# A change to a kernel

A Trainium2 kernel in raw Bass. Each change is traced through the code before it is run; then its result is given, and at the end why.

## The inputs

From the reference program:

~~~python
kernel_name = 'mk_gnn_resnorm_d4_gnn_r16_a645b5'
~~~

The reference program's inputs, by name, type and shape:

~~~text
x: float32 [3125, 64]
src: int32 [100000]
dst: int32 [100000]
edge_attr_4: float32 [100000, 4]
edge_type_9: int32 [100000]
node_vec: float32 [3125]
L0_gnn_Wq: float32 [64, 64]
L0_gnn_bq: float32 [64]
L0_gnn_Wk: float32 [64, 64]
L0_gnn_bk: float32 [64]
L0_gnn_Wv: float32 [64, 64]
L0_gnn_bv: float32 [64]
L0_gnn_Wo: float32 [64, 64]
L0_gnn_bo: float32 [64]
L0_gnn_Wf: float32 [64, 64]
L0_gnn_bf: float32 [64]
L0_gnn_gamma: float32 [64]
L0_gnn_beta: float32 [64]
L1_gnn_W: float32 [64, 64]
L1_gnn_We: float32 [3, 64]
L1_gnn_be: float32 [64]
L1_gnn_Wpre: float32 [192, 64]
L1_gnn_bpre: float32 [64]
L1_gnn_Wpost: float32 [832, 64]
L1_gnn_bpost: float32 [64]
L1_gnn_Wih: float32 [64, 192]
L1_gnn_bih: float32 [192]
L1_gnn_Whh: float32 [64, 192]
L1_gnn_bhh: float32 [192]
L2_gnn_W1a: float32 [64, 128]
L2_gnn_b1a: float32 [128]
L2_gnn_W1b: float32 [128, 128]
L2_gnn_b1b: float32 [128]
L2_gnn_W2a: float32 [128, 128]
L2_gnn_b2a: float32 [128]
L2_gnn_W2b: float32 [128, 128]
L2_gnn_b2b: float32 [128]
L2_gnn_Wlin: float32 [128, 64]
L2_gnn_blin: float32 [64]
L3_gnn_weights: float32 [3, 18, 64, 64]
L3_gnn_biases: float32 [3, 18, 64]
~~~

## The kernel

This version passes the check below. Parts that the changes do not touch are left out, as marked.

~~~python
from contextlib import ExitStack, nullcontext
import concourse.bass as bass
from concourse import mybir
F32 = mybir.dt.float32
BF16 = mybir.dt.bfloat16
I32 = mybir.dt.int32
I16 = mybir.dt.int16
U8 = mybir.dt.uint8
ALU = mybir.AluOpType
ACT = mybir.ActivationFunctionType
X_AXIS = mybir.AxisListType.X
P = 128
N, E, C, R = 3125, 100000, 64, 9
NB = 25
NP = NB * P
NV = N // NB
HEADS, HD = 4, 16
SLOTS = 16
REC = 6
EP, EW = 80, 1250
ROW = 125
NROW = E // ROW
NSTAGE = 2
STEPS = 6400
SP_ = STEPS // P
HI = 25
GW = 512
DIGITS = (0, 3, 8, 11, 16, 19, 22)
BINS = 64
BIG = 1.0e30
EPS = 1e-5
KV = 2 * C + 3
LREC = 8 * SLOTS
GBUF = SLOTS * KV
OWN = 3 * C + 3
GROUPS = [list(range(g, min(g + 4, NB))) for g in range(0, NB, 4)]
PARTS = [(0, 17), (17, 25)]
PAIRS = [list(range(g, min(g + 2, NB))) for g in range(0, NB, 2)]
def build(nc, a, out):
    dram = lambda name, shape, dt=F32: nc.dram_tensor(name, shape, dt, kind="Internal").ap()
# ... lines 41 to 56 left out
    with ExitStack() as ctx:
        sb = lambda name, shape, dt=F32: ctx.enter_context(nc.sbuf_tensor(name, shape, dt))
        sem = lambda name: ctx.enter_context(nc.semaphore(name))
        arena = sb("arena", [P, 26600])
        def at(off, parts, *shape, dt=F32):
            n = 1
            for s in shape:
                n *= s
            v = arena[0:parts, off:off + n]
            if dt != F32:
                v = v.bitcast(dt)
            if len(shape) == 2:
                v = v.rearrange("p (a b) -> p a b", b=shape[1])
            if len(shape) == 3:
                v = v.rearrange("p (a b c) -> p a b c", b=shape[1], c=shape[2])
            return v
# ... lines 73 to 88 left out
        G = [at(0, P, SLOTS, KV), at(GBUF, P, SLOTS, KV)]
# ... lines 90 to 125 left out
        T1 = sb("T1", [P, NP])
# ... lines 127 to 141 left out
        identB = sb("identB", [P, P], BF16)
        masks = [sb(f"mask{u}", [P, SLOTS])[:] for u in range(2)]
        lin = [sb(f"lin{u}", [P, 8, SLOTS]) for u in range(2)]
        row_of = [lin[u][:, 0].bitcast(I32) for u in range(2)]
        ewm, relation, neg, pos = ([lin[u][:, k] for u in range(2)] for k in (1, 2, 3, 4))
        eam = [lin[u][:, 5:8].rearrange("p k s -> p (k s)").rearrange("p (s k) -> p s k", k=3) for u in range(2)]
        eaT = [sb(f"eaT{u}", [3 * SLOTS, P])[:] for u in range(2)]
        Wslots = sb("Wslots", [3 * SLOTS, SLOTS, C])
        WeR = sb("WeR", [C, SLOTS, 3])
        score = [sb(f"score{u}", [P, SLOTS, HEADS]) for u in range(2)]
        expd = [sb(f"expd{u}", [P, SLOTS, HEADS]) for u in range(2)]
        red = sb("red", [P, 2 * C + 4])
        rel_hot = sb("rel_hot", [P, SLOTS, R])
        rel_sum = sb("rel_sum", [P, R])
        relF = sb("relF", [P, R])
        oh_lo = sb("oh_lo", [ROW, 2, 4, P], BF16)
        oh_hi = sb("oh_hi", [ROW, 2, 4, NB * R], BF16)
        part = sb("hist_part", [ROW, NROW])[:]
        code = sb("hist_code", [ROW, NROW])[:]
        htyp = at(22650, ROW, NROW, dt=I32)
        zerosb = sb("zerosb", [P, GW], BF16)
        edge_sums = sb("edge_sums", [P, 3, NB])
        ident = sb("ident", [P, P])
        nodeI = sb("nodeI", [P, NB], I32)
        nodeF = sb("nodeF", [P, NB])
        slotI = sb("slotI", [P, SLOTS], I32)
        slotF = sb("slotF", [P, SLOTS])
        relI = sb("relI", [P, R], I32)
        laneI = sb("laneI", [P, P], I16)
        codeI = sb("codeI", [P, NB * R], I16)
        gI = sb("gI", [P, SP_], I32)
        gF = sb("gF", [P, SP_])
        triU = sb("triU", [P, P])
        binI = sb("binI", [P, BINS + 1], I32)
# ... lines 176 to 218 left out
        tp = ctx.enter_context(nc.psum_tensor("tp", [P, 2, 512], F32))
        mm = ctx.enter_context(nc.psum_tensor("mm", [P, 2, 512], F32))
        l3 = ctx.enter_context(nc.psum_tensor("l3", [P, 3, 512], F32))
        hist = ctx.enter_context(nc.psum_tensor("hist", [P, 512], F32))
# ... lines 223 to 245 left out
        hist_in, hist_oh, hist_mm, hist_done, hist_out = (
            sem(n) for n in ("hist_in", "hist_oh", "hist_mm", "hist_done", "hist_out"))
# ... lines 248 to 279 left out
            def __init__(self, name, windows):
                if windows:
                    self.win_ready = sem(name + "_win_ready")
                    self.rec_landed = [sem(f"{name}_rec_landed{u}") for u in range(2)]
                    self.rec_used = sem(name + "_rec_used")
                self.rows_landed = [sem(f"{name}_rows_landed{u}") for u in range(2)]
                self.free = sem(name + "_free")
        LOOP0, LOOP1, LOOP2, LOOP3 = (Gather(f"loop{n}", n != 1) for n in range(4))
        block = ctx.enter_context(nc.Block())
        NCONST = 13
        NW = 42
        TP_H1 = 8 * len(GROUPS)
        MM_MLP = [1 + k * len(GROUPS) + 3 * len(PAIRS) for k in (3, 5)]
# ... lines 293 to 303 left out
        WMAX = 64 * (NB - 1) + 32 + SLOTS
# ... lines 305 to 317 left out
        S = lambda k: small[:, k, :]
        SI = lambda k: smallI[:, k, :]
        def bc(ap2, n):
            return ap2.unsqueeze(2).to_broadcast([ap2.shape[0], ap2.shape[1], n])
        def bm(ap2, n):
            return ap2.unsqueeze(1).to_broadcast([ap2.shape[0], n, ap2.shape[1]])
        @block.sync
        def _(sp):
# ... lines 326 to 328 left out
            dst_rows = a["dst"].rearrange("(p n) -> p n", p=EP)
            dma(dst_next[0:EP - 1], dst_rows[1:, 0:1], allow_slow_non_contiguous=True).then_inc(edges_in, 16)
            dma(dst_next[EP - 1:], dst_rows[EP - 1:, EW - 1:]).then_inc(edges_in, 16)
            dma(src_sb, a["src"].rearrange("(p n) -> p n", p=EP)).then_inc(edges_in, 16)
# ... lines 333 to 339 left out
            with sp.If(flag > 0):
                with sp.Fori(0, EP // 2) as i:
                    for u in range(2):
                        sp.wait_ge(chunk_used, 2 * i + u + 1)
                        dma(chunk[u], dst_rows[bass.ds(2 * i + u, 1)].to_broadcast([P, EW])).then_inc(chunk_in[u], 16)
                sp.wait_ge(counts_done, 1)
                dma(ptr_tab.rearrange("(p b) -> p b", b=NB), S(START_)).then_inc(ptr_set, 16)
# ... lines 347 to 353 left out
            sp.wait_ge(tmin_out, 16)
            dma(tminB, row(tmin_tab).to_broadcast([P, NROW])).then_inc(tmin_in, 16)
            sp.wait_ge(rec_built, 1)
            dma(rec_tab[0:E, :].rearrange("(p n) c -> p n c", p=EP), rec_sb).then_inc(rec_out, 16)
# ... lines 358 to 363 left out
            sp.wait_ge(plan_done, RANKS)
            dma(hsrc, a["src"].rearrange("(p n) -> p n", p=ROW)).then_inc(hist_in, 16)
            dma(htyp, a["edge_type_9"].rearrange("(p n) -> p n", p=ROW)).then_inc(hist_in, 16)
            sp.wait_ge(plan_done, CODES)
            dma(kv_rows[:, :, 2 * C:], codes[:]).then_inc(codes_out, 16)
# ... lines 369 to 383 left out
            def lin_rows(i, u):
                return lin_tab[u][bass.ds(i, 1)].rearrange("a p n -> (a p) n")
            def load_index(i, u):
                dma(lin[u][:, 0], lin_rows(i, u)[:, 0:SLOTS]).then_inc(index_in[u], 16)
            def load_attrs(i, u):
                dma(lin[u][:, 1:].rearrange("p k s -> p (k s)"), lin_rows(i, u)[:, SLOTS:]).then_inc(attrs_in[u], 16)
            pairs = sp.value_load(totI[0:1, 0:1], min_val=HI + 1, max_val=STEPS // 2 - 8)
            for u in range(2):
                sp.wait_ge(lin_out[u], 16 * (pairs + 1))
            for u in range(2):
                load_index(0, u)
                load_attrs(0, u)
            sp.wait_ge(at_out, 16 * (NB + 1))
            def load_step(i, u):
                sp.wait_ge(index_used, 2 * i + u + 1)
                load_index(i + 1, u)
                sp.wait_ge(hmin_ready, 2 * i + u + 2)
                load_attrs(i + 1, u)
            with sp.Fori(0, HI) as i:
                sp.wait_ge(pack_split, i + 1)
                dma(pack_sb, at_pack[bass.ds(i, 1)].rearrange("a p n -> (a p) n")).then_inc(pack_in, 16)
                for u in range(2):
                    load_step(i, u)
# ... lines 407 to 421 left out
        def _(pool):
# ... lines 423 to 426 left out
            pool.iota(laneI[:], pattern=[[1, P]], base=0, channel_multiplier=0,
                      allow_small_or_imprecise_dtypes=True).then_inc(consts, 1)
            pool.iota(codeI[:], pattern=[[1, NB * R]], base=0, channel_multiplier=0,
                      allow_small_or_imprecise_dtypes=True).then_inc(consts, 1)
            pool.memset(ident[:], 0.0)
            pool.memset(ones[:], 1.0).then_inc(consts, 1)
# ... lines 433 to 448 left out
            def gather(dst, table, index):
                return pool.indirect_dma_start(dst, None, table, offs(ap=index, axis=0))
            def scatter(table, index, src, **kw):
                return pool.indirect_dma_start(table, offs(ap=index, axis=0), src, None, **kw)
            pool.wait_ge(unsorted_known, 1)
            flag = pool.value_load(unsorted[0:1, 0:1], min_val=0, max_val=1)
            with pool.If(flag > 0):
# ... lines 456 to 460 left out
                with pool.Fori(0, EW) as i:
# ... lines 462 to 465 left out
                    pool.sem_inc(pool_steps, 1)
                    scatter(ptr_rows, ptr_i, next_f[0:EP], bounds_check=NP - 1, oob_is_err=False).then_inc(sort_out, 16)
                    scatter(sorted_dst, pos_i, colD).then_inc(sort_out, 16)
                    scatter(sorted_rec, pos_i, recC).then_inc(sort_out, 16)
# ... lines 470 to 474 left out
            pool.iota(colI, pattern=[[1, GW]], base=0, channel_multiplier=0,
                      allow_small_or_imprecise_dtypes=True).then_inc(col_ready, 1)
            pool.wait_ge(w_spread, 1)
            pool.affine_select(out=Wslots[:], in_=Wslots[:], compare_op=ALU.is_ge, fill=0.0, base=0,
# ... lines 479 to 488 left out
            def gather_loop(L, buf, table):
# ... lines 490 to 492 left out
                with pool.Fori(0, pairs) as i:
                    for u in range(2):
# ... lines 495 to 499 left out
                        for s in range(SLOTS):
# ... lines 501 to 506 left out
                            with (pool.If(left >= s + 1) if s else nullcontext()):
                                gather(buf[u][:, s], table, rec[u][:, s, 0:1]).then_inc(L.rows_landed[u], 16)
                pool.wait_ge(L.rec_landed[0], 16 * (pairs + 1))
                pool.sem_inc(pool_steps, 1)
            pool.wait_ge(steps_in, 16)
# ... lines 512 to 541 left out
            for b in range(NB):
                pool.wait_ge(final_done, 1 + sum(hi <= b for _, hi in PARTS))
                scatter(out, infoR[:, b, 0:1], sumL3[:, b], bounds_check=N - 1, oob_is_err=False).then_inc(
                    final_out, 16)
            pool.wait_ge(final_out, 16 * NB)
        @block.tensor
        def _(pe):
            ring = {"tp": 0, "mm": 0}
            def transpose_group(aps):
                k = ring["tp"]
                if k >= 2:
                    pe.wait_ge(tp_evac, k - 1)
                for j, ap in enumerate(aps):
                    last = pe.transpose(tp[0:ap.shape[1], k % 2, j * P:(j + 1) * P], ap, ident[:])
                last.then_inc(tp_full, 1)
                ring["tp"] = k + 1
            def transpose_all(src, w=None):
                for g in GROUPS:
                    transpose_group([src(b) for b in g])
                pe.wait_ge(tp_evac, ring["tp"])
            def product_group(parts):
                k = ring["mm"]
                if k >= 2:
                    pe.wait_ge(mm_evac, k - 1)
                for rows, cols, terms in parts:
                    for t, (l, r) in enumerate(terms):
                        last = pe.matmul(mm[0:rows, k % 2, cols[0]:cols[1]], l, r,
                                         start=(t == 0), stop=(t == len(terms) - 1))
                last.then_inc(mm_full, 1)
                ring["mm"] = k + 1
            cols = lambda b: slice(b * P, (b + 1) * P)
            pe.wait_ge(consts, NCONST)
            pe.wait_ge(descents_found, 1)
            pe.matmul(l3[:, 2, 0:2], ones[0:EP, :], descents, start=True, stop=True).then_inc(descents_summed, 1)
            pe.wait_ge(unsorted_known, 1)
            flag = pe.value_load(unsorted[0:1, 0:1], min_val=0, max_val=1)
            with pe.If(flag > 0):
                with pe.Fori(0, EW) as i:
                    pe.wait_ge(column_ready, i + 1)
                    pe.matmul(l3[:, 2, 0:P], colF.to_broadcast([P, P]), ident[:], start=True, stop=True).then_inc(
                        column_spread, 1)
            pe.wait_ge(consts, NCONST)
# ... lines 584 to 595 left out
            pe.wait_ge(plan_done, STARTS)
            pe.matmul(l3[0:P - 1, 1, 0:1], ident[:, 1:P], S(START_)[:, 0:1], start=True, stop=True).then_inc(
                plan_sums, 1)
            pe.wait_ge(plan_done, BINNED)
            pe.matmul(l3[:, 2, 0:BINS], triU[:], own_bin[:], start=True, stop=False)
            pe.matmul(l3[:, 2, 0:BINS], ones[:], reach[:, 1:], start=False, stop=True).then_inc(plan_sums, 1)
            pe.wait_ge(plan_done, MAXIMA)
            pe.transpose(l3[0:NB, 0, 0:P], S(BLKMAX_), ident[:]).then_inc(plan_sums, 1)
            pe.wait_ge(plan_done, ROUNDS)
            pe.matmul(l3[:, 1, 0:NB], bcast[:, 0], triI[:], start=True, stop=True)
            pe.matmul(l3[:, 1, NB:2 * NB], bcast[:, 0], triE[:], start=True, stop=True)
            pe.matmul(l3[:, 1, 2 * NB:3 * NB], bcast[:, 1], ident[0:NB, 0:NB], start=True, stop=True).then_inc(
                plan_sums, 1)
            def clear_counts():
                pe.matmul(l3[:, 0, :], zerosb[:, 0:P], zerosb[:], start=True, stop=True)
            def count_slots(hot):
                for j in range(4):
                    last = pe.matmul(l3[:, 0, :], identB[:], hot[:, j], start=False, stop=True, skip_group_check=True)
                return last
            def transpose_counts(done):
                pe.wait_ge(at_ready, done)
                pe.wait_ge(a_copied, done)
                for c in range(GW // P):
                    last = pe.transpose(tp[:, 0, c * P:(c + 1) * P], packed[:, c * P:(c + 1) * P], ident[:])
                last.then_inc(at_full, 1)
            pe.wait_ge(tp_evac, ring["tp"])
            pe.wait_ge(mm_evac, ring["mm"])
            pe.wait_ge(steps_in, 16)
            pe.wait_ge(oh_ready, 1)
            clear_counts()
            pe.drain().then_inc(at_full, 1)
            pairs = pe.value_load(totI[0:1, 0:1], min_val=HI + 1, max_val=STEPS // 2 - 8)
            with pe.Fori(0, pairs) as i:
                for u in range(2):
                    word = pe.value_load(stepW[0:1, bass.ds(2 * i + u, 1)], min_val=0, max_val=WMAX)
                    new = word & 32
                    pe.wait_ge(ohA_ready, 2 * i + u + 1)
                    count_slots(onehotA).then_inc(ohA_summed, 1)
                    with pe.If(new > 0):
                        pe.wait_ge(a_copied, finished(word))
                        clear_counts()
                    for q in range(3):
                        pe.wait_ge(oh_ready, 6 * i + 3 * u + q + 2)
                        count_slots(onehot[:, (u + q) % 2]).then_inc(oh_summed, 1)
                    with pe.If(new > 0):
                        transpose_counts(finished(word))
            pe.wait_ge(ohA_ready, 2 * pairs + 1)
            count_slots(onehotA).then_inc(ohA_summed, 1)
            transpose_counts(NB)
            pe.wait_ge(at_ready, NB + 1)
            pe.wait_ge(sums_done, WV)
            transpose_all(lambda b: sR[:, b])
            pe.wait_ge(ones_back, 1)
            for g in GROUPS:
                product_group([(P, (C * j, C * (j + 1)), [(T1[0:C + 1, cols(b)], Wo[:])])
                               for j, b in enumerate(g)])
            pe.wait_ge(x_done, X1)
            transpose_all(lambda b: x1R[:, b])
            for g in GROUPS:
                product_group([(C, (0, P * len(g)), [(W1[:], T2[0:C, g[0] * P:(g[-1] + 1) * P])])])
            pe.wait_ge(mm_evac, ring["mm"])
            for pair in PAIRS:
                product_group([(P, (4 * C * j, 4 * C * j + 3 * C), [(T1[0:C + 1, cols(b)], Wabm[:])])
                               for j, b in enumerate(pair)])
            def step1(i, u, with_hist):
                pe.wait_ge(attrs_in[u], 16 * (i + 1))
                pe.matmul(tp[0:3 * SLOTS, u, 0:P], eam[u].rearrange("p s k -> p (s k)"), ident[:],
                          start=True, stop=True).then_inc(attrsT_full, 1)
                pe.wait_ge(attrsT_ready, 2 * i + u + 1)
                pe.wait_ge(h_ready, 2 * i + u + 1)
                for j in range(2):
                    last = pe.matmul(mm[:, j, :], eaT[u], Wslots[:, 8 * j:8 * j + 8].rearrange("p s c -> p (s c)"),
                                     start=True, stop=True)
                last.then_inc(edge_terms, 1)
                for q in range(4 if with_hist else 0):
                    pe.wait_ge(hist_oh, 8 * i + 4 * u + q + 2)
                    for j in range(4):
                        last = pe.matmul(hist[:, 0:NB * R], oh_lo[:, q % 2, j], oh_hi[:, q % 2, j],
                                         start=False, stop=True, skip_group_check=True)
                    last.then_inc(hist_mm, 1)
            pe.wait_ge(mm_evac, ring["mm"])
            pe.wait_ge(w_diag, 1)
            pe.wait_ge(hist_oh, 1)
            pe.matmul(hist[:, 0:NB * R], zerosb[:, 0:P], zerosb[:, 0:NB * R], start=True, stop=True)
            pairs = pe.value_load(totI[0:1, 0:1], min_val=HI + 1, max_val=STEPS // 2 - 8)
            with pe.Fori(0, HI) as i:
                for u in range(2):
                    step1(i, u, True)
            with pe.Fori(HI, pairs) as i:
                for u in range(2):
                    step1(i, u, False)
            pe.wait_ge(edges_counted, 1)
            pe.matmul(l3[:, 2, 0:1], ones[:], totF[:, 0:1], start=True, stop=True).then_inc(edges_known, 1)
            pe.wait_ge(sums_done, AGG)
            for h in range(2):
                for g in GROUPS:
                    transpose_group([agg[:, b, 2 * h:2 * h + 2].rearrange("p a c -> p (a c)") for b in g])
            pe.wait_ge(tp_evac, ring["tp"])
            for g in GROUPS:
# ... lines 695 to 708 left out
            def mlp(Wa, Wb, src, rows):
                transpose_all(src)
                for g in GROUPS:
                    product_group([(P, (0, P * len(g)), [(Wa[:], T1[0:rows, g[0] * P:(g[-1] + 1) * P])])])
                first = ring["mm"] - len(GROUPS)
                for n, g in enumerate(GROUPS):
                    pe.wait_ge(mm_evac, first + n + 1)
                    product_group([(P, (0, P * len(g)), [(Wb[:], T2[:, g[0] * P:(g[-1] + 1) * P])])])
                pe.wait_ge(mm_evac, ring["mm"])
            def conv(c, parts):
# ... lines 719 to 721 left out
                with pe.Fori(0, 5) as i:
                    for k in range(5):
                        pe.wait_ge(at_in[k], 16 * (i + 5 * c + 1))
                        pe.wait_ge(conv_evac, 5 * i + (k + 25 * c + 1))
                        for t in range(NB):
                            last = pe.matmul(conv_banks[k][:, 0:w], atL[k][:, cols(t)],
                                             parts[:, t].rearrange("p k c -> p (k c)"),
                                             start=(t == 0), stop=(t == NB - 1))
                        last.then_inc(conv_full, 1)
            pe.wait_ge(x_done, X2)
            big = pe.value_load(totI[0:1, 2:3], min_val=0, max_val=1)
# ... lines 733 to 745 left out
            for b in range(NB):
# ... lines 747 to 749 left out
                for j in range(3):
                    last = pe.matmul(rel_banks[b % 2][j][:, 0:6 * C], T1[0:C + 1, cols(b)],
                                     Wrel[:, 6 * j:6 * j + 6].rearrange("k r n -> k (r n)"), start=True, stop=True)
                last.then_inc(l3_full, 1)
        @block.scalar
        def _(act):
            row = lambda v: v.rearrange("(a n) -> a n", a=1)
            ring = {"tp": 0, "mm": 0, "q": 0}
            def copy_transposed(dst, n, width):
                k = ring["tp"]
                act.wait_ge(tp_full, k + 1)
                act.activation(dst, tp[0:width, k % 2, 0:n], ACT.Copy).then_inc(tp_evac, 1)
                ring["tp"] = k + 1
            def copy_all(dst, width):
                for g in GROUPS:
                    copy_transposed(dst[0:width, g[0] * P:(g[-1] + 1) * P], P * len(g), width)
            def asked():
                act.wait_ge(act_q, ring["q"] + 1)
                ring["q"] += 1
            n = 0
            def w(dst, src):
                nonlocal n
                act.dma_start(dst, src).then_inc(w_in, 16)
                n += 1
# ... lines 774 to 806 left out
            def copy_counts(done):
                act.wait_ge(at_full, done)
                act.activation(packed, l3[:, 0, :], ACT.Copy).then_inc(a_copied, 1)
            def copy_tiles(done):
                act.wait_ge(at_out, 16 * done)
                act.wait_ge(at_full, done + 1)
                act.activation(atS, tp[:, 0, :], ACT.Copy).then_inc(at_ready, 1)
# ... lines 814 to 817 left out
            with act.Fori(0, pairs) as i:
                for u in range(2):
# ... lines 820 to 831 left out
                    for j in range(0, 4, 2):
# ... lines 833 to 839 left out
                        if j == 0:
                            act.drain()
                    last.then_inc(ohA_ready, 1)
                    with act.If(new > 0):
                        copy_tiles(finished(word))
            act.wait_ge(ohA_summed, 2 * pairs + 1)
            copy_counts(NB)
            copy_tiles(NB)
            copy_all(T1, C)
            def std(lo=0, hi=NB):
                asked()
                act.activation(S(STD_)[:, lo:hi], S(VAR_)[:, lo:hi], ACT.Sqrt, bias=epsb[:], scale=1.0 / C).then_inc(
                    act_r, 1)
# ... lines 853 to 856 left out
            def unpack(i):
                act.wait_ge(pack_split, i + 2)
                act.wait_ge(at_stored, 16 * (i + 1))
                sums = lambda k: edge_sums[:, k, bass.ds(i, 1)]
                act.activation(a_un3[:, 0], digits_of(even_sb)[:, 0:3], ACT.Copy, accum_out=sums(0))
                act.activation(a_un3[:, 1], digits_of(odd_sb)[:, 0:3], ACT.Copy, accum_out=sums(1))
                act.activation(a_un[:, 6 * GW:], digits_of(top_sb)[:, 0], ACT.Copy, accum_out=sums(2))
                act.drain().then_inc(pack_cast, 1)
                act.dma_start(at_tab[bass.ds(i, 1)].rearrange("a p n -> (a p) n"), a_un).then_inc(at_stored, 16)
            def step1(i, u, with_unpack):
                if True:
                    act.wait_ge(attrsT_full, 2 * i + u + 1)
                    act.activation(eaT[u], tp[0:3 * SLOTS, u, 0:P], ACT.Copy).then_inc(attrsT_ready, 1)
                    act.wait_ge(h_ready, 2 * i + u + 2)
                    act.activation(hh[u][:, :, C:2 * C], hh[u][:, :, 0:C], ACT.Square)
                    for dst, bias in ((hmax[u], neg[u]), (hmin[u], pos[u])):
                        for s in range(SLOTS):
                            last = act.activation(dst[:, s], hh[u][:, s, 0:C], ACT.Identity, bias=bias[:, s:s + 1])
                    last.then_inc(hmin_ready, 1)
                if with_unpack:
                    unpack(i)
# ... lines 878 to 896 left out
            for first in (True, False):
                copy_all(T1, C if first else P)
                for layer in range(2):
                    for g in GROUPS:
# ... lines 901 to 903 left out
                        act.activation((T2 if layer == 0 else hT)[:, g[0] * P:g[0] * P + n], mm[:, k % 2, 0:n], ACT.Relu,
                                       bias=bcol[:, (0 if first else 2) + layer:(0 if first else 2) + layer + 1]).then_inc(
                                           mm_evac, 1)
                if first:
# ... lines 908 to 912 left out
            for lo, hi, b in ((lo, hi, b) for lo, hi in PARTS for b in range(lo, hi)):
# ... lines 914 to 916 left out
                for k in range(6):
                    r = 12 + k
                    last = act.activation(prodL3[b % 2][:, r * C:(r + 1) * C], rel_banks[b % 2][2][:, k * C:(k + 1) * C],
                                          ACT.Copy, scale=cntR[:, b].rearrange("p a r -> p (a r)")[:, r:r + 1])
                last.then_inc(l3_usedA, 1)
                if b == hi - 1:
                    std(lo, hi)
        @block.vector
        def _(dve):
# ... lines 926 to 928 left out
            def mm_take(fn):
                k = ring["mm"]
                dve.wait_ge(mm_full, k + 1)
                fn(mm[:, k % 2]).then_inc(mm_evac, 1)
                ring["mm"] = k + 1
            def ask(ins):
                ins.then_inc(act_q, 1)
                ring["q"] += 1
                dve.wait_ge(act_r, ring["q"])
# ... lines 938 to 961 left out
            def build_records():
                dve.tensor_copy(rec_sb[:, :, 0], src_sb)
                dve.tensor_copy(rec_sb[:, :, 5], typ_sb)
                dve.tensor_copy(rec_sb[:, :, 1:5], attr_sb.bitcast(I32))
                d()
# ... lines 967 to 990 left out
                def load_column(i):
                    dve.tensor_copy(colD, dst_sb[:, bass.ds(i, 1)])
                    dve.tensor_copy(colF[0:EP], dst_sb[:, bass.ds(i, 1)])
                    dve.tensor_copy(recC.unsqueeze(1), rec_sb[:, bass.ds(i, 1), :])
                    d().then_inc(column_ready, 1)
# ... lines 996 to 1022 left out
            d().then_inc(dst_final, 1)
            dve.tensor_copy(tmin_small, dst_sb[:, 0:EW:ROW]).then_inc(tmin_cast, 1)
            with dve.If(flag < 1):
                build_records()
# ... lines 1027 to 1056 left out
            dve.tensor_copy(edgeB[:].rearrange("p a c -> p (a c)"), mm[:, ring["mm"] % 2, 0:4 * C])
            dve.tensor_copy(Wslots[:], bm(mm[0:3 * SLOTS, ring["mm"] % 2, 5 * C:6 * C], SLOTS)).then_inc(w_spread, 1)
            ts(lsum[:, 1:2], mm[:, ring["mm"] % 2, 4 * C:4 * C + 1], 1.0 / N, None, op0=ALU.mult).then_inc(mm_evac, 1)
            ring["mm"] += 1
# ... lines 1061 to 1067 left out
            d()
            stt(out=S(START_), in0=S(K_), scalar=float(ROW), in1=S(CNT_), op0=ALU.mult, op1=ALU.add).then_inc(plan_done, 1)
            dve.memset(S(DEG_), 0.0)
            tt(earlier, bc(binF[:, 0:NB], NB), bm(binF[:, 0:NB], NB), ALU.is_gt)
# ... lines 1072 to 1117 left out
            d()
            stt(out=SI(3), in0=SI(4), scalar=float(NB), in1=SI(2), op0=ALU.mult, op1=ALU.add).then_inc(plan_done, 1)
            d()
            dve.tensor_copy(codes[:, :, 2], SI(3))
# ... lines 1122 to 1188 left out
            ts(tabF[:, 1], tabF[:, 1], 0.0, float(SLOTS), op0=ALU.max, op1=ALU.min)
            stt(out=tabF[:, 0], in0=tabF[:, 2], scalar=32.0, in1=tabF[:, 0], op0=ALU.mult, op1=ALU.add)
            d()
            tt(tabI[:], tabF[:, 0], tabF[:, 1], ALU.add)
            d().then_inc(plan_done, 1)
            dve.wait_ge(rec_out, 32)
            for u in range(2):
                dve.memset(G[u], 0.0)
            dve.wait_ge(hist_in, 32)
            ts(hsrc_q, hsrc, 5243.0, None, op0=ALU.mult)
            d()
            ts(hsrc_q, hsrc_q, 17, None, op0=ALU.logical_shift_right)
            d()
            dve.tensor_copy(part, hsrc_q)
            d()
            stt(out=code, in0=part, scalar=-float(NB), in1=hsrc, op0=ALU.mult, op1=ALU.add)
            d()
            stt(out=code, in0=code, scalar=float(R), in1=htyp, op0=ALU.mult, op1=ALU.add)
            d().then_inc(hist_oh, 1)
            dve.memset(onehotA, 0.0)
            dve.wait_ge(info_in, 16)
            dve.tensor_copy(S(PTR_), infoR[:, :, 1])
            dve.tensor_copy(S(END_), infoR[:, :, 2])
            d()
            tt(S(DEGR_), S(END_), S(PTR_), ALU.subtract)
            d()
            dve.tensor_copy(S(REM_), S(DEGR_))
            dve.memset(accV, 0.0)
            d()
            landed = [dve.alloc_register(f"rows_expected{u}") for u in range(2)]
            before = dve.alloc_register("word_before")
            word = [dve.alloc_register(f"word{u}") for u in range(2)]
            ahead = [dve.alloc_register(f"word_ahead{u}") for u in range(2)]
            block_in = lambda reg: nc.s_assert_within(dve.snap(reg) >> 6, 0, NB - 1)
            def load_word(reg, g):
                w = dve.value_load(stepW[0:1, bass.ds(g, 1)], min_val=0, max_val=WMAX)
                dve.reg_mov(reg, dve.snap(w))
            def expect_rows(u):
                left = dve.snap(word[u]) & 31
                dve.reg_add(landed[u], landed[u], dve.snap(left * 16))
            def wait_rows(L, u):
                dve.wait_ge(L.rows_landed[u], dve.snap(landed[u]))
            def prepare_step(g, u):
                load_word(ahead[u], g + 2)
                expect_rows(u)
            def end_step(u):
                dve.reg_mov(before, word[u])
                dve.reg_mov(word[u], ahead[u])
            def begin_loop(L, windows=True):
                dve.reg_mov(before, 0)
                for u in range(2):
                    dve.reg_mov(landed[u], 0)
                    load_word(word[u], u)
                    if windows:
                        next_window(L, u, block_in(word[u]))
                prepare_step(0, 0)
                if windows:
                    d().then_inc(L.rec_used, 1)
                d().then_inc(L.free, 2)
            def next_window(L, u, blk):
                p_ = small[:, PTR_, bass.ds(blk, 1)]
                ts(win[u][:], p_, float(E), None, op0=ALU.min)
                d()
                tt(p_, p_, small[:, PER_, bass.ds(blk, 1)], ALU.add)
                d().then_inc(L.win_ready, 1)
            def step_head(L, i, u):
                blk = block_in(word[u])
                dve.wait_ge(L.rec_landed[u], 16 * (i + 1))
                next_window(L, u, block_in(ahead[u]))
                r_ = small[:, REM_, bass.ds(blk, 1)]
                stt(out=masks[u], in0=slotF[:], scalar=r_, in1=slotOK[:, bass.ds(blk, 1), :].rearrange("p a s -> p (a s)"),
                    op0=ALU.is_lt, op1=ALU.mult)
                d()
                tt(r_, r_, small[:, PER_, bass.ds(blk, 1)], ALU.subtract)
                return blk
            def reset_loop():
                dve.tensor_copy(S(PTR_), infoR[:, :, 1])
                dve.tensor_copy(S(REM_), S(DEGR_))
            dve.wait_ge(steps_in, 16)
            dve.wait_ge(own_in, 16)
            begin_loop(LOOP0)
            for u in range(2):
                d().then_inc(lin_out[u], 16)
            dve.wait_ge(steps_in, 16)
            dve.wait_ge(col_ready, 1)
            d().then_inc(oh_summed, 2)
            d().then_inc(ohA_ready, 1)
            d().then_inc(oh_ready, 1)
            def step0(i, u):
                blk = step_head(LOOP0, i, u)
                wait_rows(LOOP0, u)
                q_ = ownR[:, bass.ds(blk, 1), 0:C].to_broadcast([P, SLOTS, C])
                tt(prod[:, :, 0:C], G[u][:, :, 0:C], q_, ALU.mult)
                prepare_step(2 * i + u + 1, 1 - u)
                d()
                red_(score[u][:], prod[:, :, 0:C].rearrange("p s (h c) -> p s h c", h=HEADS), X_AXIS, ALU.add)
                d()
                ts(score[u][:], score[u][:], -40.0, 40.0, op0=ALU.max, op1=ALU.min).then_inc(score_ready, 1)
                tt(digit[u], G[u][:, :, 2 * C + 1], masks[u], ALU.mult)
                dve.wait_ge(lin_out[u], 16 * (i + 1))
                ea = rec[u][:].bitcast(F32)
                dve.tensor_copy(row_of[u], G[u][:, :, 2 * C + 2])
                tt(ewm[u], ea[:, :, 4], masks[u], ALU.mult)
                stt(out=relation[u], in0=rec[u][:, :, 5], scalar=1.0, in1=masks[u], op0=ALU.add, op1=ALU.mult)
                ts(neg[u], masks[u], 1.0, BIG, op0=ALU.subtract, op1=ALU.mult)
                ts(pos[u], masks[u], 1.0, -BIG, op0=ALU.subtract, op1=ALU.mult)
                ts(negcode[u], G[u][:, SLOTS - 4:, 2 * C], -1.0, None, op0=ALU.mult)
                d()
                ts(negdigit[u], digit[u][:, SLOTS - 4:], -1.0, None, op0=ALU.mult).then_inc(ohA_operands, 1)
                tt(eam[u], ea[:, :, 1:4], bc(ewm[u], 3), ALU.mult).then_inc(LOOP0.rec_used, 1)
                d().then_inc(lin_ready, 1)
                for q in range(3):
                    dve.wait_ge(oh_summed, 6 * i + 3 * u + q + 1)
                    for j in range(4):
                        s = 4 * q + j
                        last = ts(onehot[:, (u + q) % 2, j], colI, G[u][:, s, 2 * C:2 * C + 1], digit[u][:, s:s + 1],
                                  op0=ALU.is_equal, op1=ALU.mult)
                    last.then_inc(oh_ready, 1)
                dve.wait_ge(exp_ready, 2 * i + u + 1)
                e_ = weighted[u][:, :, C:C + HEADS]
                tt(e_, expd[u][:], bc(masks[u], HEADS), ALU.mult)
                d()
                tt(weighted[u][:, :, 0:C].rearrange("p s (h c) -> p s h c", h=HEADS),
                   G[u][:, :, C:2 * C].rearrange("p s (h c) -> p s h c", h=HEADS),
                   e_.unsqueeze(3).to_broadcast([P, SLOTS, HEADS, HD]), ALU.mult)
                end_step(u)
                d().then_inc(LOOP0.free, 1)
                for n in (8, 4, 2):
                    tt(weighted[u][:, 0:n], weighted[u][:, 0:n], weighted[u][:, n:2 * n], ALU.add)
                    d()
                for k in range(2):
                    v_ = accV[:, bass.ds(blk, 1), :]
                    tt(v_, v_, weighted[u][:, k:k + 1], ALU.add)
                    d()
            pairs = dve.value_load(totI[0:1, 0:1], min_val=HI + 1, max_val=STEPS // 2 - 8)
            with dve.Fori(0, pairs) as i:
                for u in range(2):
                    step0(i, u)
            dve.wait_ge(LOOP0.rec_landed[0], 16 * (pairs + 1))
            dve.wait_ge(at_full, NB + 1)
            dve.wait_ge(at_out, 16 * (NB + 1))
            flat3 = lambda ap: ap.rearrange("p b c -> p (b c)")
            scr = prod.rearrange("p s c -> p (s c)")[:, 0:NB * C].rearrange("p (b c) -> p b c", c=C)
            def layernorm(dst, src, lo=0, hi=NB):
                dst, src, tmp = dst[:, lo:hi], src[:, lo:hi], scr[:, lo:hi]
                mu, var, std = (S(k)[:, lo:hi] for k in (MU_, VAR_, STD_))
                red_(mu, src, X_AXIS, ALU.add)
                d()
                ts(mu, mu, 1.0 / C, None, op0=ALU.mult)
                d()
                tt(src, src, bc(mu, C), ALU.subtract)
                d()
                tt(tmp, src, src, ALU.mult)
# ... lines 1342 to 1376 left out
            for g in GROUPS:
                n = P * len(g)
                mm_take(lambda bank: dve.tensor_copy(T1[0:C, g[0] * P:g[0] * P + n], bank[0:C, 0:n]))
            for pair in PAIRS:
                k = ring["mm"]
                dve.wait_ge(mm_full, k + 1)
                s = slice(pair[0], pair[-1] + 1)
                v = mm[:, k % 2].rearrange("p (b c) -> p b c", c=4 * C)[:, 0:len(pair)]
                tt(aR[:, s], v[:, :, 0:C], bm(edgeB[:, 0], len(pair)), ALU.add)
                dve.tensor_copy(sR[:, s], v[:, :, C:2 * C]).then_inc(ab_done, 1)
                dve.tensor_copy(mpR[:, s], v[:, :, 2 * C:3 * C]).then_inc(mm_evac, 1)
                ring["mm"] += 1
            dve.memset(accMx, -BIG)
            dve.memset(accMn, BIG)
            dve.memset(accS, 0.0)
            begin_loop(LOOP1, windows=False)
            dve.memset(hmax[1], -BIG)
            dve.memset(hmin[1], BIG)
            dve.memset(hh[1], 0.0)
            d().then_inc(hmin_ready, 1)
            d().then_inc(hist_mm, 2)
            d().then_inc(pack_split, 1)
            d().then_inc(pack_cast, 1)
            d().then_inc(at_stored, 16)
            d().then_inc(h_ready, 1)
            def add_step(g, u):
                blk = block_in(before)
                folds = ((hh[u], accS, ALU.add), (hmax[u], accMx, ALU.max), (hmin[u], accMn, ALU.min))
                dve.wait_ge(hmin_ready, g + 1)
                for n in (8, 4, 2, 1):
                    for t, acc, op in folds:
                        tt(t[:, 0:n], t[:, 0:n], t[:, n:2 * n], op)
                    d()
                for t, acc, op in folds:
                    v_ = acc[:, bass.ds(blk, 1), :]
                    tt(v_, v_, t[:, 0:1], op)
                d()
            def step1(i, u, with_hist):
                blk = block_in(word[u])
                h = hh[u][:, :, 0:C]
                wait_rows(LOOP1, u)
                tt(h, G1[u], aR[:, bass.ds(blk, 1), :].to_broadcast([P, SLOTS, C]), ALU.add).then_inc(index_used, 1)
                dve.wait_ge(attrs_in[u], 16 * (i + 1))
                prepare_step(2 * i + u + 1, 1 - u)
                d().then_inc(LOOP1.free, 1)
                tt(h, h, bc(ewm[u], C), ALU.mult)
                tt(rel_hot[:], bc(relation[u], R), bm(relF[:], SLOTS), ALU.is_equal)
                d()
                red_(rel_sum[:], rel_hot[:].rearrange("p s r -> p r s"), X_AXIS, ALU.add)
                d()
                v_ = accT[:, bass.ds(blk, 1), :]
                tt(v_, v_, rel_sum[:].unsqueeze(1), ALU.add)
                dve.wait_ge(edge_terms, 2 * i + u + 1)
                tt(h, h, mm[:].rearrange("p a (s c) -> p (a s) c", c=C), ALU.add).then_inc(h_ready, 1)
                for q in range(4 if with_hist else 0):
                    dve.wait_ge(hist_mm, 8 * i + 4 * u + q + 1)
                    for j in range(4):
                        t = bass.ds(16 * (2 * i + u) + 4 * q + j, 1)
                        ts(oh_lo[:, q % 2, j], laneI[0:ROW], part[:, t], None, op0=ALU.is_equal)
                        last = ts(oh_hi[:, q % 2, j], codeI[0:ROW], code[:, t], None, op0=ALU.is_equal)
                    last.then_inc(hist_oh, 1)
                if with_hist and u == 0:
                    dve.wait_ge(pack_in, 16 * (i + 1))
                    dve.wait_ge(pack_cast, i + 1)
                    ts(even_sb, pack_sb, 0x070707, None, op0=ALU.bitwise_and)
                    ts(odd_sb, pack_sb, 3, 0x071F1F, op0=ALU.logical_shift_right, op1=ALU.bitwise_and)
                    ts(top_sb, pack_sb[:, 0:P], 22, 3, op0=ALU.logical_shift_right, op1=ALU.bitwise_and)
                    d().then_inc(pack_split, 1)
                add_step(2 * i + u, 1 - u)
                end_step(u)
            with dve.Fori(0, HI) as i:
                for u in range(2):
                    step1(i, u, True)
            with dve.Fori(HI, pairs) as i:
                for u in range(2):
                    step1(i, u, False)
            d()
            add_step(2 * pairs, 1)
            dve.wait_ge(pack_cast, NB + 1)
            red_(totF[:, 0:1], edge_sums[:].rearrange("p k b -> p (k b)"), X_AXIS, ALU.add)
            d().then_inc(edges_counted, 1)
            dve.wait_ge(hist_mm, 8 * HI + 2)
            dve.tensor_copy(histo[:], hist[:, 0:NB * R]).then_inc(hist_done, 1)
            ts(S(HAS_), S(DEGR_), 0.0, None, op0=ALU.is_gt)
            ts(S(LOGD_), S(DEGR_), 1.0, None, op0=ALU.max)
            d()
            dve.reciprocal(S(SAFE_), S(LOGD_))
            dve.reciprocal(lsum[:, 0:1], lsum[:, 1:2])
            ask(d())
            ts(S(RATIO_), S(LOGD_), lsum[:, 0:1], None, op0=ALU.mult)
            tt(accS1, accS1, bc(S(SAFE_), C), ALU.mult)
            tt(accS2, accS2, bc(S(SAFE_), C), ALU.mult)
            d()
            tt(scr, accS1, accS1, ALU.mult)
            d()
            tt(accS2, accS2, scr, ALU.subtract)
            d()
# ... lines 1474 to 1485 left out
            for g in GROUPS:
# ... lines 1487 to 1490 left out
                tt(mpR[:, s], mpR[:, s], v[:, :, 0:C], ALU.add)
                tt(sR[:, s], v[:, :, C:2 * C], bc(S(RATIO_)[:, s], C), ALU.mult).then_inc(mm_evac, 1)
                ring["mm"] += 1
            d()
# ... lines 1495 to 1518 left out
            def sum_loop(L, buf, acc, w):
# ... lines 1520 to 1524 left out
                with dve.Fori(0, pairs) as i:
                    for u in range(2):
                        blk = step_head(L, i, u)
                        wait_rows(L, u)
                        tt(prod[:, :, 0:w], buf[u], bc(masks[u], w), ALU.mult).then_inc(L.rec_used, 1)
                        prepare_step(2 * i + u + 1, 1 - u)
                        d()
# ... lines 1532 to 1536 left out
                        d().then_inc(L.free, 1)
                dve.wait_ge(L.rec_landed[0], 16 * (pairs + 1))
                reset_loop()
            def conv_sums(c, src, parts, acc, w):
# ... lines 1541 to 1594 left out
            for lo, hi, b in ((lo, hi, b) for lo, hi in PARTS for b in range(lo, hi)):
                dve.wait_ge(l3_full, b + 1)
                for j in range(2):
                    last = tt(prodL3[b % 2][:, 6 * C * j:6 * C * (j + 1)].rearrange("p (r c) -> p r c", c=C),
                              rel_banks[b % 2][j][:, 0:6 * C].rearrange("p (r c) -> p r c", c=C),
                              bc(cnts[:, b, 6 * j:6 * j + 6], C), ALU.mult)
                last.then_inc(l3_used, 1)
                d()
                dve.wait_ge(l3_usedA, b + 1)
# ... lines 1604 to 1614 left out
INPUTS = ["x", "src", "dst", "edge_attr_4", "edge_type_9", "node_vec",
# ... lines 1616 to 1619 left out
def kernel(**inputs):
# ... lines 1621 to 1626 left out
    for name in INPUTS:
        v = np.ascontiguousarray(inputs[name])
        arrays["in_" + name] = v
        args[name] = nc.dram_tensor("in_" + name, v.shape, mb.dt.from_np(v.dtype), kind="ExternalInput").ap()
    out = nc.dram_tensor("out_0", (N, C), mb.dt.float32, kind="ExternalOutput").ap()
# ... lines 1632 to 1635 left out
~~~

## The check

Each version is built for the chip and then run in the instruction-level simulator with its race detector on. The run must end, and the outputs must be finite and agree with the reference within bounds. A version can fail by a data race, a semaphore race, a deadlock, NaN or inf, wrong values, a read of memory that it has not written, or a refusal by the build. The simulator fills memory that was never written with NaN and refuses most reads of bytes that still belong to an earlier tile.

## Change 1, to the kernel above

~~~diff
--- before.py
+++ after.py
@@ -154,10 +154,16 @@
         rel_hot = sb("rel_hot", [P, SLOTS, R])
         rel_sum = sb("rel_sum", [P, R])
         relF = sb("relF", [P, R])
-        oh_lo = sb("oh_lo", [ROW, 2, 4, P], BF16)
-        oh_hi = sb("oh_hi", [ROW, 2, 4, NB * R], BF16)
-        part = sb("hist_part", [ROW, NROW])[:]
-        code = sb("hist_code", [ROW, NROW])[:]
+        oh_lo = sb("oh_lo", [ROW, 2, P, 8], BF16)
+        hots = lambda v: v[0:ROW].bitcast(BF16).rearrange("p (c j) -> p c j", j=8)
+        oh_hi = [[hots(T1[:, 1024 + 900 * u:1924 + 900 * u]) for u in range(2)],
+                 [hots(arena[:, o:o + 900]) for o in (1120, 25400)]]
+        lane_of = [hots(arena[:, o:o + 512]) for o in (22860, 12768)]
+        code_of = [hots(arena[:, o:o + 900]) for o in (20474, 3140)]
+        part = at(24000, ROW, NROW)
+        code = at(24800, ROW, NROW)
+        partB = sb("hist_part", [ROW, NROW], BF16)[:]
+        codeB = sb("hist_code", [ROW, NROW], BF16)[:]
         htyp = at(22650, ROW, NROW, dt=I32)
         zerosb = sb("zerosb", [P, GW], BF16)
         edge_sums = sb("edge_sums", [P, 3, NB])
@@ -622,11 +628,19 @@
             pe.wait_ge(mm_evac, ring["mm"])
             pe.wait_ge(steps_in, 16)
             pe.wait_ge(oh_ready, 1)
+            pe.wait_ge(hist_oh, 1)
+            pe.matmul(hist[:, 0:NB * R], zerosb[:, 0:P], zerosb[:, 0:NB * R], start=True, stop=True)
             clear_counts()
+            def count_types(n, g, u):
+                pe.wait_ge(hist_oh, g + 2)
+                for j in range(8):
+                    last = pe.matmul(hist[:, 0:NB * R], oh_lo[:, u, :, j], oh_hi[n][u][:, :, j],
+                                     start=False, stop=True, skip_group_check=True)
+                last.then_inc(hist_mm, 1)
             pe.drain().then_inc(at_full, 1)
             pairs = pe.value_load(totI[0:1, 0:1], min_val=HI + 1, max_val=STEPS // 2 - 8)
-            with pe.Fori(0, pairs) as i:
-                for u in range(2):
+            def step0(i, u, with_hist):
+                if True:
                     word = pe.value_load(stepW[0:1, bass.ds(2 * i + u, 1)], min_val=0, max_val=WMAX)
                     new = word & 32
                     pe.wait_ge(ohA_ready, 2 * i + u + 1)
@@ -639,6 +653,14 @@
                         count_slots(onehot[:, (u + q) % 2]).then_inc(oh_summed, 1)
                     with pe.If(new > 0):
                         transpose_counts(finished(word))
+                    if with_hist:
+                        count_types(0, 2 * i + u, u)
+            with pe.Fori(0, HI) as i:
+                for u in range(2):
+                    step0(i, u, True)
+            with pe.Fori(HI, pairs) as i:
+                for u in range(2):
+                    step0(i, u, False)
             pe.wait_ge(ohA_ready, 2 * pairs + 1)
             count_slots(onehotA).then_inc(ohA_summed, 1)
             transpose_counts(NB)
@@ -667,16 +689,10 @@
                     last = pe.matmul(mm[:, j, :], eaT[u], Wslots[:, 8 * j:8 * j + 8].rearrange("p s c -> p (s c)"),
                                      start=True, stop=True)
                 last.then_inc(edge_terms, 1)
-                for q in range(4 if with_hist else 0):
-                    pe.wait_ge(hist_oh, 8 * i + 4 * u + q + 2)
-                    for j in range(4):
-                        last = pe.matmul(hist[:, 0:NB * R], oh_lo[:, q % 2, j], oh_hi[:, q % 2, j],
-                                         start=False, stop=True, skip_group_check=True)
-                    last.then_inc(hist_mm, 1)
+                if with_hist:
+                    count_types(1, 2 * i + u + 2 * HI, u)
             pe.wait_ge(mm_evac, ring["mm"])
             pe.wait_ge(w_diag, 1)
-            pe.wait_ge(hist_oh, 1)
-            pe.matmul(hist[:, 0:NB * R], zerosb[:, 0:P], zerosb[:, 0:NB * R], start=True, stop=True)
             pairs = pe.value_load(totI[0:1, 0:1], min_val=HI + 1, max_val=STEPS // 2 - 8)
             with pe.Fori(0, HI) as i:
                 for u in range(2):
@@ -1203,7 +1219,11 @@
             d()
             stt(out=code, in0=part, scalar=-float(NB), in1=hsrc, op0=ALU.mult, op1=ALU.add)
             d()
-            stt(out=code, in0=code, scalar=float(R), in1=htyp, op0=ALU.mult, op1=ALU.add)
+            stt(out=codeB, in0=code, scalar=float(R), in1=htyp, op0=ALU.mult, op1=ALU.add)
+            dve.tensor_copy(partB, part)
+            d()
+            dve.tensor_copy(lane_of[0], bc(laneI[0:ROW], 8))
+            dve.tensor_copy(code_of[0], bc(codeI[0:ROW], 8))
             d().then_inc(hist_oh, 1)
             dve.memset(onehotA, 0.0)
             dve.wait_ge(info_in, 16)
@@ -1271,10 +1291,16 @@
                 d().then_inc(lin_out[u], 16)
             dve.wait_ge(steps_in, 16)
             dve.wait_ge(col_ready, 1)
+            d().then_inc(hist_mm, 2)
             d().then_inc(oh_summed, 2)
             d().then_inc(ohA_ready, 1)
             d().then_inc(oh_ready, 1)
-            def step0(i, u):
+            def type_hots(n, g, t, u):
+                dve.wait_ge(hist_mm, g + 1)
+                cols = bass.ds(t, 8)
+                tt(oh_lo[:, u], lane_of[n], bm(partB[:, cols], P), ALU.is_equal)
+                tt(oh_hi[n][u], code_of[n], bm(codeB[:, cols], NB * R), ALU.is_equal).then_inc(hist_oh, 1)
+            def step0(i, u, with_hist):
                 blk = step_head(LOOP0, i, u)
                 wait_rows(LOOP0, u)
                 q_ = ownR[:, bass.ds(blk, 1), 0:C].to_broadcast([P, SLOTS, C])
@@ -1304,6 +1330,8 @@
                         last = ts(onehot[:, (u + q) % 2, j], colI, G[u][:, s, 2 * C:2 * C + 1], digit[u][:, s:s + 1],
                                   op0=ALU.is_equal, op1=ALU.mult)
                     last.then_inc(oh_ready, 1)
+                if with_hist:
+                    type_hots(0, 2 * i + u, 8 * (2 * i + u), u)
                 dve.wait_ge(exp_ready, 2 * i + u + 1)
                 e_ = weighted[u][:, :, C:C + HEADS]
                 tt(e_, expd[u][:], bc(masks[u], HEADS), ALU.mult)
@@ -1321,9 +1349,12 @@
                     tt(v_, v_, weighted[u][:, k:k + 1], ALU.add)
                     d()
             pairs = dve.value_load(totI[0:1, 0:1], min_val=HI + 1, max_val=STEPS // 2 - 8)
-            with dve.Fori(0, pairs) as i:
+            with dve.Fori(0, HI) as i:
                 for u in range(2):
-                    step0(i, u)
+                    step0(i, u, True)
+            with dve.Fori(HI, pairs) as i:
+                for u in range(2):
+                    step0(i, u, False)
             dve.wait_ge(LOOP0.rec_landed[0], 16 * (pairs + 1))
             dve.wait_ge(at_full, NB + 1)
             dve.wait_ge(at_out, 16 * (NB + 1))
@@ -1389,12 +1420,13 @@
             dve.memset(accMx, -BIG)
             dve.memset(accMn, BIG)
             dve.memset(accS, 0.0)
+            dve.tensor_copy(lane_of[1], bc(laneI[0:ROW], 8))
+            dve.tensor_copy(code_of[1], bc(codeI[0:ROW], 8))
             begin_loop(LOOP1, windows=False)
             dve.memset(hmax[1], -BIG)
             dve.memset(hmin[1], BIG)
             dve.memset(hh[1], 0.0)
             d().then_inc(hmin_ready, 1)
-            d().then_inc(hist_mm, 2)
             d().then_inc(pack_split, 1)
             d().then_inc(pack_cast, 1)
             d().then_inc(at_stored, 16)
@@ -1428,13 +1460,8 @@
                 tt(v_, v_, rel_sum[:].unsqueeze(1), ALU.add)
                 dve.wait_ge(edge_terms, 2 * i + u + 1)
                 tt(h, h, mm[:].rearrange("p a (s c) -> p (a s) c", c=C), ALU.add).then_inc(h_ready, 1)
-                for q in range(4 if with_hist else 0):
-                    dve.wait_ge(hist_mm, 8 * i + 4 * u + q + 1)
-                    for j in range(4):
-                        t = bass.ds(16 * (2 * i + u) + 4 * q + j, 1)
-                        ts(oh_lo[:, q % 2, j], laneI[0:ROW], part[:, t], None, op0=ALU.is_equal)
-                        last = ts(oh_hi[:, q % 2, j], codeI[0:ROW], code[:, t], None, op0=ALU.is_equal)
-                    last.then_inc(hist_oh, 1)
+                if with_hist:
+                    type_hots(1, 2 * i + u + 2 * HI, 8 * (2 * i + u) + 16 * HI, u)
                 if with_hist and u == 0:
                     dve.wait_ge(pack_in, 16 * (i + 1))
                     dve.wait_ge(pack_cast, i + 1)
@@ -1455,7 +1482,7 @@
             dve.wait_ge(pack_cast, NB + 1)
             red_(totF[:, 0:1], edge_sums[:].rearrange("p k b -> p (k b)"), X_AXIS, ALU.add)
             d().then_inc(edges_counted, 1)
-            dve.wait_ge(hist_mm, 8 * HI + 2)
+            dve.wait_ge(hist_mm, 4 * HI + 2)
             dve.tensor_copy(histo[:], hist[:, 0:NB * R]).then_inc(hist_done, 1)
             ts(S(HAS_), S(DEGR_), 0.0, None, op0=ALU.is_gt)
             ts(S(LOGD_), S(DEGR_), 1.0, None, op0=ALU.max)
~~~

### Trace

1. Hunks in order.
 - Buffers: `oh_lo` becomes [125, 2, 128, 8] bf16. `oh_hi[0]` lies in `T1` columns 1024..2824. `oh_hi[1]` lies in `arena` 1120..2020 and 25400..26300. `lane_of` is at 22860 and 12768, `code_of` at 20474 and 3140, `part` at 24000, `code` at 24800; `partB` and `codeB` are new bf16 tensors.
 - PE prelude: the `hist` zeroing moves before loop 0, and `count_types` is added.
 - PE loop 0: split at HI, with `count_types(0, ...)` at each step's end in the first part.
 - PE loop 1: four groups of four become one group of eight; the old zeroing goes.
 - DVE preparation: `codeB`, `partB`, `lane_of[0]`, `code_of[0]`.
 - DVE loop 0: the `hist_mm` seed of 2 moves here, `type_hots` is added, the loop is split.
 - DVE before loop 1: `lane_of[1]` and `code_of[1]` are filled, the seed is gone.
 - DVE loop 1: `type_hots(1, ...)`; the final wait becomes `4 * HI + 2`.

2. View sizes. `hots` takes 125 rows and views fp32 columns as bf16. 900 columns give 1800 = 225 * 8, and 512 give 1024 = 128 * 8. `T1` has 3200 columns, so 2824 is inside. `arena` has 26600 columns; the highest end is 26300. Each view rearranges evenly.

3. Does every edge get counted once? `NROW` is 800. Loop 0 uses `t = 8 * (2 * i + u)`: 0, 8, 16; at i=12, u=0 it is 192; the last is 392, covering up to 399. Loop 1 adds `16 * HI` = 400: first 400, last 792, covering up to 799. That is 100 steps of 8 columns, or 800 columns of 125 rows: 100000 edges.

4. Are bf16 codes exact? `part` is the node divided by 25, at most 124. The code is (node mod 25) * 9 + type, at most 224. `laneI` reaches 127, `codeI` 224. All integers up to 256 are exact in bf16, so `is_equal` decides as before. The `stt` computes in fp32 and only its result is rounded.

5. Shapes in `type_hots`. `bm(partB[:, cols], P)` is [125, 128, 8], as are `lane_of[n]` and `oh_lo[:, u]`. `bm(codeB[:, cols], 225)` is [125, 225, 8], matching `code_of[n]` and `oh_hi[n][u]`. All inputs are in SBUF from partition 0, so the quadrant hazard in the Trainium skill's VectorE page does not arise. The matmul takes [125, 128] and [125, 225] at step 8 and writes 225 fp32 columns, 900 bytes, in one bank.

6. `hist_oh` values. Preparation gives 1. Step g makes it g+2, and PE waits for `g + 2`. At g=0 it waits 2; at g=49, 51; at g=50, loop 1's first, 52; at g=99, 101. Only the vector engine increments it. The `oh_lo` write precedes the `oh_hi` write on the same in-order queue, and the increment sits on the second.

7. `hist_mm` values. Seed 2, plus one per group. Before step g the vector engine waits for `g + 1`, so g-1 groups are complete, up to group g-2. That group last read buffer u = g mod 2. Since 2 * HI = 50 is even, parity holds across loops: g=50 waits 51, meaning groups 0..48 are done, and `oh_lo[:, 0]` was last read by group 48. The final wait is 102 = 2 + 100. The seed is also ordered before the first PE increment, because PE needs `hist_oh` 2, produced after the seed. Two incrementers therefore do not race.

8. Can loop 0 now deadlock? PE at step g first finishes the three `oh_ready` groups and any `transpose_counts`, then waits for `type_hots` of g. The vector engine reaches that call directly after its third one-hot group of g, before `exp_ready`. Its only wait there is for PE group g-2. At its first one-hot of step g it had already waited `oh_summed >= 3g+1`; with seed 2 that means 3g-1 groups, inside PE step g-1, hence after PE's group g-2 in PE order. No new wait reaches forward. For g=0 and g=1, values 1 and 2 are met by the seed.

9. Zeroing of `hist`. `start=True` on 225 columns with `zerosb` clears the bank bits and writes zeros; subsequent `start=False` groups accumulate. `zerosb` is already needed by the adjacent `clear_counts`, and the `oh_ready` wait still stands before both. The four PSUM tensors take 2+2+3+1 banks, so `hist` is alone in its bank; no printed work between the loops writes it. The vector engine reads it only after 102. PE program order separates matmuls between the loops.

10. Removed PE wait `hist_oh, 1` near loop 1: it moved earlier, and its increment comes before the seed of `oh_ready`, so it is met. `w_diag` remains before loop 1 where `Wslots` needs it.

11. Does `lane_of[0]`, 22860..23372, destroy `htyp`, 22650..23450? They overlap. The last read of `htyp` is the `stt` into `codeB`, followed by `d()`, then the copy to `lane_of[0]`. The DMA that filled it was waited for with `hist_in, 32`. Drain order closes this one, and also `part` into `partB`.

12. `oh_hi[1][1]` at 25400 overlaps the old `code`, 24800..25600. Only `codeB` is read in loop 1, so `code` is dead. `oh_hi[1][0]` and `code_of[1]` lie in `G[0]` (0..2096) and `G[1]` (2096..4192). `G` is last read in loop 0 by the vector engine, after each gather was waited for by `wait_rows`. Loop 1's rows need 16*64 = 1024 columns per buffer; a placement at 0 and 2096 would end at 1024 and 3120, just below 1120 and 3140. The definition of `G1` is not printed.

13. `T1` in loop 0. Act's next printed write is `copy_all(T1, C)`, which waits for `tp_full` from PE transposes issued after every loop 0 group. Matmuls complete in program order, so the one-hot reads are over. Row 64 is gated by `ones_back` before use in products; who restores it is not printed. The earlier `T1` products were evacuated before the loop.

14. Other arena neighbours (accumulators, `prod`, packed tiles, `hsrc`, table staging) are defined in lines left out, so the liveness of 20474, 12768, 24000 and 25400 cannot be checked. No printed line contradicts it.

15. Split loops. `pairs` is at least HI+1, so `Fori(HI, pairs)` is valid. `word`, `ahead`, `landed` and `before` are registers and carry across. Pool, Act and SP loops still see the same values per step. Loop 1's fills of `lane_of[1]` and `code_of[1]` are followed by `d()` in `begin_loop`. The named tensors shrink: 3600 and 3200 bytes leave, 2048 come.

16. Weighing: counts, buffer parity, coverage, exactness and the wait graph all close. The riskiest new access is the family of overlays, with `lane_of[0]` over `htyp` closed by the `d()` after `partB`, and `T1` closed by PE order and `tp_full`. Remaining doubt is an unseen arena tenant, which would show as a race or wrong values. The forecast is a pass.

Verdict before the run: it passes the check (chance of passing: 75 in 100).

### Result

The version passed the check. It also gave the right result on a Trainium2 chip.

## Why change 1 passed

A near version failed with a data race:

~~~text
RaceCondition: Single-core race (core 0)
WRITE(arena) without proper synchronization with prior op READ(arena) which is DVE instruction #187, but this WRITE is only synchronized with DVE instructions through #186.
Prior Instruction I-5324 : DVE TensorScalarPtr out=[dt.bfloat16@hist_code_set:[[800, 125], [1, 800]]] in=[dt.float32@arena_set+24800:[[26600, 125], [1, 800]], 9, dt.int32@arena_set+22650:[[26600, 125], [1, 800]]] op0=AluOpType.mult reverse0=False op1=AluOpType.add reverse1=False apply_transpose=False is_tensor_scalar_addr=False is_scalar_tensor_tensor=True is_tensor_tensor_scan=False negate_second_output=False 
[cut]
~~~

From that version to this one:

~~~diff
--- before.py
+++ after.py
@@ -1222,4 +1222,5 @@
             stt(out=codeB, in0=code, scalar=float(R), in1=htyp, op0=ALU.mult, op1=ALU.add)
             dve.tensor_copy(partB, part)
+            d()
             dve.tensor_copy(lane_of[0], bc(laneI[0:ROW], 8))
             dve.tensor_copy(code_of[0], bc(codeI[0:ROW], 8))
~~~

The easiest place to break is where `lane_of[0]` is first filled. `htyp` is `at(22650, ROW, NROW, dt=I32)`, columns 22650 to 23450, and `lane_of[0]` takes 22860 to 23372 of the same `arena`. The `stt(out=codeB, ...)` reads `htyp`, and two instructions later `dve.tensor_copy(lane_of[0], ...)` overwrites part of it. The `d()` after `dve.tensor_copy(partB, part)` orders that write behind the read.

The near version lacks only this `d()`. Its message names the prior read, the instruction with output `hist_code_set` and inputs at `arena_set+24800` and `arena_set+22650`, which is that `stt`; it is DVE #187, while the write is synchronized only through #186. The writer is cut off. It is likely the `lane_of[0]` copy, since `code_of[0]` covers 20474 to 21374 and meets neither input.

The deciding rule comes from the message: two vector instructions in program order still need synchronization when the later one overwrites what the earlier one reads. What the chip does without the `d()` is not run.

The counts also close: 100 groups of 8 columns cover 800, buffer parity holds because 2 * HI = 50 is even, and the last wait is 102 = 2 + 100.

The trace in hindsight. The forecast was right. Step 11 decided it: it found the overlap of `lane_of[0]` with `htyp` and closed it with the `d()`, the very line the near version lacks. Recounted: 100 edge groups, waits 51 and 52 across the loop border, 102 at the end, 2096 columns for each `G`, and a net saving of 4752 bytes all agree. 

Step 12 rested on a guessed placement of `G1`, step 13 left the restoring of row 64 open, and step 14 left the other `arena` tenants open. The pass settles these for the run: no race and right values, on the chip too.

To carry over. When a change lays a new buffer over a dead `arena` region, find the last read of the old bytes and check that a drain or wait stands between it and the first write, even when both are on the vector engine.
